# Similarity-softmax residual followed by a group-routed mixture-of-experts layer

A Trainium2 kernel in raw Bass, and a series of changes to it. Each change is traced through the code, then its result is given.

The kernel normalises 1024 tokens in eight 128-row tiles, multiplies them with a projected context, normalises the similarities, and adds a gated softmax to `x`. It then normalises again, picks four experts per token from two of four groups, and runs two shared slices and sixteen experts over each half of 512 tokens, which gives 36 steps in `each_step`. Products of the feed-forward part use high and low parts of the operands; those of the weights and activations are held in two buffers selected by `par`, and `down` sums into `acc_ps`. Each engine has one hand-written queue, and the eight PSUM banks are used again for several stages. Only semaphores order the queues, through increments such as `act_done`, `acthi_done` and `down_done` and waits on their counts.

## The inputs

The reference program's inputs, by name, type and shape:

~~~text
x: float32 [4, 256, 256]
ctx_512: float32 [4, 256, 64]
g_xattn: float32 [1]
g_ffn: float32 [1]
L0_xattn_W_k: float32 [64, 64]
L0_xattn_b_k: float32 [64]
L0_xattn_ln_gamma: float32 [256]
L0_xattn_ln_beta: float32 [256]
L0_ffn_gate_weight: float32 [16, 256]
L0_ffn_e_score_correction_bias: float32 [16]
L0_ffn_gate_w: float32 [16, 128, 256]
L0_ffn_up_w: float32 [16, 128, 256]
L0_ffn_down_w: float32 [16, 256, 128]
L0_ffn_sh_gate_w: float32 [256, 256]
L0_ffn_sh_up_w: float32 [256, 256]
L0_ffn_sh_down_w: float32 [256, 256]
~~~

## The kernel

This version passes the check below.

~~~python
from contextlib import ExitStack
import concourse.bass as bass
from concourse import mybir
F32 = mybir.dt.float32
F32R = mybir.dt.float32r
ALU = mybir.AluOpType
ACT = mybir.ActivationFunctionType
AX = mybir.AxisListType
P = 128
B, S, D = 4, 256, 256
CD = 64
E, FE = 16, 128
FS = 256
GROUPS, TOPK_GROUPS, TOPK = 4, 2, 4
ROUTED_SCALE = 2.5
NT = B * S // P
HALF = 4
HTOK = HALF * P
C = D // P
NSH = FS // P
NF = NSH + E
WCOL = 2 * C * P + D
GU = 2 * C * P
SIM_SCALE = float(D) ** -0.5
LN_EPS, SIM_EPS = 1e-5, 1e-6
PEN = float(2.0 ** 127)
OUT_OF_GROUP = -PEN / 2
WEIGHTED_LAST = (NSH, NSH + 1)
V_GAMMA, V_BETA, V_BIAS, V_GATES = 0, S, 2 * S, 2 * S + E
VROW = 2 * S + E + 2
def build(nc, x, ctxw, vecs, route_w, w_packed, out):
    x_v = x.rearrange("(t p) d -> p t d", p=P)
    out_v = out.rearrange("(t p) d -> p t d", p=P)
    w_v = w_packed.rearrange("n p c -> p n c")
    weight_rows = nc.dram_tensor("weight_rows", (2 * E, HTOK), F32, kind="Internal").ap()
    with ExitStack() as ctx:
        def sb(name, shape, dt=F32):
            return ctx.enter_context(nc.sbuf_tensor(name, shape, dt))
        def sem(name):
            return ctx.enter_context(nc.semaphore(name))
        bank = [ctx.enter_context(nc.psum_tensor(f"bank{i}", [P, 512], F32)) for i in range(8)]
        gate_ps, up_ps = bank[0:2], bank[2:4]
        acc_ps = [bank[4:6], bank[6:8]]
        kv_ps, kvT_ps = bank[4], [bank[5], bank[6], bank[5], bank[5]]
        lnT_ps = [bank[0], bank[1], bank[6], bank[7]]
        qT_ps = [bank[2], bank[3], bank[6], bank[7]]
        sim_ps = [bank[0], bank[1], bank[6], bank[7]]
        hT_ps = [bank[2], bank[3], bank[6], bank[7]]
        logitT_ps, logit_ps = [bank[4], bank[6]], [bank[5], bank[7]]
        first_row_ps = bank[6]
        ident = sb("ident", [P, P])
        before = sb("before", [P, GROUPS, GROUPS])
        zeros = sb("zeros", [P, HTOK], F32R)
        half_neg = sb("half_neg", [P, 2])
        vec = sb("vec", [P, VROW])
        gamma, beta = vec[:, V_GAMMA:V_GAMMA + S], vec[:, V_BETA:V_BETA + S]
        gamma_scaled = sb("gamma_scaled", [P, S])
        gates = sb("gates", [P, 2])
        cw = sb("cw", [CD + 1, B * S + CD])
        gw = sb("gw", [P, C, E])
        gw_parts = sb("gw_parts", [P, C, 2 * E], F32R)
        kv = sb("kv", [P, NT, CD])
        kvT = sb("kvT", [CD, B * S])
        xs = sb("xs", [P, NT, D])
        ln = sb("ln", [P, NT, D])
        lnT = sb("lnT", [P, B, C, S])
        qT = sb("qT", [CD, B, S])
        centred = sb("centred", [P, NT, S])
        logit = sb("logit", [P, NT, S])
        prob = sb("prob", [P, NT, S])
        x1 = sb("x1", [P, NT, D])
        hid = ln
        hT_hi = sb("hT_hi", [P, 2, C, HTOK], F32R)
        hT_lo = sb("hT_lo", [P, 2, C, HTOK], F32R)
        stats = sb("stats", [P, 3, NT, 6])
        meanvar = sb("meanvar", [P, 3, NT, 2])
        var_eps = sb("var_eps", [P, 3, NT])
        rstd = sb("rstd", [P, 3, NT])
        shift = sb("shift", [P, HALF])
        neg_max = sb("neg_max", [P, NT])
        exp_sum = sb("exp_sum", [P, NT])
        exp_rec = sb("exp_rec", [P, NT])
        attn_scale = sb("attn_scale", [P, NT])
        logitT = sb("logitT", [2 * E, 2, HTOK])
        route_logit = sb("route_logit", [P, 2, HALF, E])
        inv_score = sb("inv_score", [P, 2, HALF, E])
        score = sb("score", [P, NT, E])
        choice = sb("choice", [P, HALF, E])
        pairs = sb("pairs", [P, HALF * GROUPS, 6])
        gscore = sb("gscore", [P, HALF, GROUPS])
        beats = sb("beats", [P, HALF, GROUPS * GROUPS])
        ties = sb("ties", [P, HALF, GROUPS * GROUPS])
        rank = sb("rank", [P, HALF * GROUPS])
        masked = sb("masked", [P, HALF, E])
        top8 = sb("top8", [P, HALF, 8])
        replaced = sb("replaced", [P, HALF, E])
        picked = sb("picked", [P, HALF, E])
        pick_w = sb("pick_w", [P, HALF, E])
        w_sum = sb("w_sum", [P, HALF])
        w_rec = sb("w_rec", [P, HALF])
        w_tok = sb("w_tok", [P, 2, E, HALF])
        w_blk = sb("w_blk", [P, 2, E * HALF])
        w_raw = sb("w_raw", [P, NF, WCOL])
        w_hi, w_lo = sb("w_hi", [P, 2, WCOL], F32R), sb("w_lo", [P, 2, WCOL], F32R)
        w_row = sb("w_row", [P, 2, HTOK])
        silu_g = sb("silu_g", [P, 2, HTOK])
        weighted = sb("weighted", [P, 2, HTOK])
        act_f = sb("act_f", [P, 2, HTOK])
        act_hi, act_lo = sb("act_hi", [P, 2, HTOK], F32R), sb("act_lo", [P, 2, HTOK], F32R)
        x_in = [sem(f"x_in{b}") for b in range(B)]
        ctxw_in, vec_in, gw_in = sem("ctxw_in"), sem("vec_in"), sem("gw_in")
        w_in = [sem(f"w_in{i}") for i in range(2)]
        row_in = [sem(f"row_in{i}") for i in range(2)]
        rows_out = [sem(f"rows_out{c}") for c in range(2)]
        out_done = sem("out_done")
        ident_ready, consts_ready = sem("ident_ready"), sem("consts_ready")
        gates_ready, zeros_ready, warm_done = sem("gates_ready"), sem("zeros_ready"), sem("warm_done")
        kv_done, kvT_done = sem("kv_done"), sem("kvT_done")
        kv_ready, kvT_ready = sem("kv_ready"), sem("kvT_ready")
        dve_order = sem("dve_order")
        var_ready, rstd_ready = sem("var_ready"), sem("rstd_ready")
        def per_batch(name):
            return [sem(f"{name}{b}") for b in range(B)]
        ln_ready, lnT_done, lnT_ready = per_batch("ln_ready"), per_batch("lnT_done"), per_batch("lnT_ready")
        qT_done, qT_ready = per_batch("qT_done"), per_batch("qT_ready")
        sim_done, sim_read = per_batch("sim_done"), per_batch("sim_read")
        logits_ready, scale_ready, x1_ready = per_batch("logits_ready"), per_batch("scale_ready"), per_batch("x1_ready")
        max_ready, exp_ready = per_batch("max_ready"), per_batch("exp_ready")
        hid_ready, hT_done = per_batch("hid_ready"), per_batch("hT_done")
        hThi_ready, hTlo_ready = per_batch("hThi_ready"), per_batch("hTlo_ready")
        scaled_ready, gamma_ready, shift_ready = sem("scaled_ready"), sem("gamma_ready"), sem("shift_ready")
        gwhi_ready, gwlo_ready = sem("gwhi_ready"), sem("gwlo_ready")
        logitT_done, logitT_ready = sem("logitT_done"), sem("logitT_ready")
        logit_done, route_logit_ready, score_ready = sem("logit_done"), sem("route_logit_ready"), sem("score_ready")
        weights_ready, blk_ready, first_row_done = sem("weights_ready"), sem("blk_ready"), sem("first_row_done")
        hi_gu, hi_d = sem("hi_gu"), sem("hi_d")
        lo_gu, lo_d = sem("lo_gu"), sem("lo_d")
        gate_done, up_done, down_done = sem("gate_done"), sem("up_done"), sem("down_done")
        silu_done, weighted_done = sem("silu_done"), sem("weighted_done")
        act_done, acthi_done, actlo_done = sem("act_done"), sem("acthi_done"), sem("actlo_done")
        res_ready = sem("res_ready")
        block = ctx.enter_context(nc.Block())
        def tiles(b):
            return (2 * b, 2 * b + 1)
        def batch_cols(b):
            return slice(b % 2 * S, (b % 2 + 1) * S)
        def spans(first):
            return (slice(0, S), slice(S, HTOK)) if first == 2 * NF - 1 else (slice(0, HTOK),)
        def summed(b):
            return NF if b < 2 else 2 * NF - 2 + b
        def each_step(eng, step, between):
            def straight(first, last):
                for k in range(first, last):
                    step(k, k % 2, k)
                    for piece in between.get(k, ()):
                        piece()
            def loop(first, last):
                with eng.Fori(first // 2, last // 2) as j:
                    for s in range(2):
                        step(2 * j + s, s, first)
            straight(0, NF + 2)
            loop(NF + 2, 2 * NF - 2)
            straight(2 * NF - 2, 2 * NF)
        @block.sync
        def _(sp):
            def load_slice(n, par):
                sp.dma_start(w_raw[:, bass.ds(n, 1), :], w_v[:, bass.ds(n, 1), :]).then_inc(w_in[par], 16)
            def load_row(row, par):
                sp.dma_start(w_row[:, par, :], weight_rows[bass.ds(row, 1), :].partition_broadcast(P)
                             .rearrange("p o t -> p (o t)")).then_inc(row_in[par], 16)
            def write_rows(h):
                sp.wait_ge(blk_ready, h + 1)
                rows = weight_rows[h * E:(h + 1) * E, :].rearrange("(c n) (t q k) -> c q (n t) k", c=2, q=4, k=32)
                for c in range(2):
                    sp.dma_start(rows[c], w_blk[:, h, 32 * c:32 * c + 32]).then_inc(rows_out[c], 16)
            for b in range(B):
                sp.dma_start(xs[:, 2 * b:2 * b + 2, :], x_v[:, 2 * b:2 * b + 2, :]).then_inc(x_in[b], 16)
            ahead = 8
            for n in range(ahead):
                if n >= 2:
                    sp.wait_ge(w_in[n % 2], 16 * (n // 2))
                load_slice(n, n % 2)
            write_rows(0)
            sp.wait_ge(rows_out[0], 16)
            load_row(1, 1)
            sp.wait_ge(rows_out[1], 16)
            with sp.Fori(ahead // 2, NF // 2) as j:
                for s in range(2):
                    sp.wait_ge(w_in[s], 16 * j)
                    load_slice(2 * j + s, s)
                    sp.wait_ge(act_done, 2 * j + (s + 1 - ahead + NSH))
                    load_row(2 * j + (s + 2 - ahead), s)
            with sp.Fori(NF // 2, NF // 2 + (E - 2 - (NF - ahead)) // 2) as j:
                for s in range(2):
                    sp.wait_ge(act_done, 2 * j + (s + 1 - ahead + NSH))
                    load_row(2 * j + (s + 2 - ahead), s)
            write_rows(1)
            for c in range(2):
                sp.wait_ge(rows_out[c], 32)
            with sp.Fori(E // 2, E) as j:
                for s in range(2):
                    sp.wait_ge(act_done, 2 * j + (s - 1 + 2 * NSH))
                    load_row(2 * j + s, s)
            for b in range(B):
                sp.wait_ge(res_ready, b + 1)
                sp.dma_start(out_v[:, 2 * b:2 * b + 2, :], x1[:, 2 * b:2 * b + 2, :]).then_inc(out_done, 16)
            sp.wait_ge(out_done, 16 * B)
        @block.gpsimd
        def _(pool):
            nc.gpsimd.memset(half_neg[:], -0.5).then_inc(consts_ready, 1)
            nc.gpsimd.memset(ident[:], 0.0).then_inc(ident_ready, 1)
            pool.wait_ge(ident_ready, 1)
            nc.gpsimd.affine_select(out=ident[:], in_=ident[:], compare_op=ALU.not_equal, fill=1.0,
                                    base=0, pattern=[[-1, P]], channel_multiplier=1).then_inc(ident_ready, 1)
            nc.gpsimd.memset(before[:], 0.0).then_inc(consts_ready, 1)
            pool.wait_ge(consts_ready, 2)
            for g in range(GROUPS):
                nc.gpsimd.memset(before[:, g, g:g + 1], 0.5 - TOPK_GROUPS).then_inc(consts_ready, 1)
                if g >= 1:
                    nc.gpsimd.memset(before[:, g, 0:g], 1.0).then_inc(consts_ready, 1)
            roots = [0]
            def root(layer, b):
                roots[0] += 1
                pool.wait_ge(var_ready, roots[0])
                t = slice(2 * b, 2 * b + 2)
                nc.gpsimd.tensor_tensor(rstd[:, layer, t], var_eps[:, layer, t], half_neg[:], ALU.pow)\
                  .then_inc(rstd_ready, 1)
            def low(k, n, par, cols, high, done):
                pool.wait_ge(high, k + 1)
                nc.gpsimd.tensor_tensor(w_lo[:, par, cols], w_raw[:, bass.ds(n, 1), cols].rearrange("p o c -> p (o c)"),
                                        w_hi[:, par, cols].bitcast(F32), ALU.subtract).then_inc(done, 1)
            def low_gu(k, n, par):
                low(k, n, par, slice(0, GU), hi_gu, lo_gu)
            def low_d(k, n, par):
                low(k, n, par, slice(GU, WCOL), hi_d, lo_d)
            def step(k, par, first):
                base = 0 if first + 2 < NF else NF
                if first + 2 < 2 * NF:
                    low_gu(k + 2, k + (2 - base), par)
                base = 0 if first + 1 < NF else NF
                if first + 1 < 2 * NF:
                    low_d(k + 1, k + (1 - base), 1 - par)
            for b in range(B):
                root(0, b)
            pool.wait_ge(gwhi_ready, 1)
            nc.gpsimd.tensor_tensor(gw_parts[:, :, E:2 * E], gw[:], gw_parts[:, :, 0:E].bitcast(F32), ALU.subtract)\
              .then_inc(gwlo_ready, 1)
            low_gu(0, 0, 0)
            root(1, 0)
            root(1, 1)
            pool.wait_ge(scaled_ready, 1)
            nc.gpsimd.tensor_tensor(x1[:, 3, :], prob[:, 3, :], xs[:, 3, :], ALU.add).then_inc(x1_ready[1], 1)
            root(2, 0)
            root(2, 1)
            pool.wait_ge(hid_ready[1], 2)
            low_d(0, 0, 0)
            low_gu(1, 1, 1)
            root(1, 2)
            each_step(pool, step, {2: [lambda: root(1, 3)], 8: [lambda: root(2, 2)], 10: [lambda: root(2, 3)]})
        @block.scalar
        def _(act):
            act.dma_start(cw[:], ctxw).then_inc(ctxw_in, 16)
            act.dma_start(vec[:], vecs.partition_broadcast(P).rearrange("p o v -> p (o v)")).then_inc(vec_in, 16)
            act.dma_start(gw[:], route_w.rearrange("(c p) e -> p c e", p=P)).then_inc(gw_in, 16)
            def high(n, par, cols, done):
                nc.scalar.copy(w_hi[:, par, cols], w_raw[:, bass.ds(n, 1), cols].rearrange("p o c -> p (o c)"))\
                  .then_inc(done, 1)
            def high_gu(k, n, par, landed, free=True):
                if landed is not None:
                    act.wait_ge(w_in[par], landed)
                if free:
                    act.wait_ge(up_done, k - 1)
                high(n, par, slice(0, GU), hi_gu)
            def high_d(k, n, par, free=True):
                if free:
                    act.wait_ge(down_done, k - 1)
                high(n, par, slice(GU, WCOL), hi_d)
            def kvT_copy(b):
                act.wait_ge(kvT_done, b + 1)
                nc.scalar.copy(kvT[:, b * S:(b + 1) * S], kvT_ps[b][0:CD, batch_cols(b)]).then_inc(kvT_ready, 1)
            def kv_copy(h):
                act.wait_ge(kv_done, h + 1)
                nc.scalar.copy(kv[:, HALF * h:HALF * h + HALF, :].rearrange("p t d -> p (t d)"),
                               kv_ps[:, 0:HALF * CD]).then_inc(kv_ready, 1)
            def ln_copy(b):
                act.wait_ge(lnT_done[b], 1)
                nc.scalar.copy(lnT[:, b, :, :].rearrange("p c t -> p (c t)"), lnT_ps[b][:, :])\
                  .then_inc(lnT_ready[b], 1)
            def q_copy(b):
                act.wait_ge(qT_done[b], 1)
                nc.scalar.copy(qT[:, b, :], qT_ps[b][0:CD, 0:S]).then_inc(qT_ready[b], 1)
            def softmax_exp(b):
                act.wait_ge(max_ready[b], 1)
                for t in tiles(b):
                    nc.scalar.activation(prob[:, t, :], logit[:, t, :], ACT.Exp, bias=neg_max[:, t:t + 1],
                                         accum_out=exp_sum[:, t:t + 1]).then_inc(exp_ready[b], 1)
            def hidden_high(b):
                act.wait_ge(hT_done[b], 1)
                nc.scalar.copy(hT_hi[:, b // 2, :, b % 2 * S:(b % 2 + 1) * S],
                               hT_ps[b][:, :].rearrange("p (c t) -> p c t", c=C)).then_inc(hThi_ready[b], 1)
            def logitT_copy(h):
                act.wait_ge(logitT_done, h + 1)
                nc.scalar.copy(logitT[:, h, :], logitT_ps[h][0:2 * E, :]).then_inc(logitT_ready, 1)
            def logit_exp(h):
                act.wait_ge(route_logit_ready, h + 1)
                nc.scalar.activation(inv_score[:, h, :, :], route_logit[:, h, :, :], ACT.Exp, scale=-1.0)\
                  .then_inc(score_ready, 1)
            def step(k, par, first):
                act.wait_ge(gate_done, k + 1)
                if first >= 2:
                    act.wait_ge(act_done, k - 1)
                nc.scalar.activation(silu_g[:, par, :], gate_ps[par][:, :], ACT.Silu).then_inc(silu_done, 1)
                if first in table_change:
                    table_change[first]()
                base = 0 if first + 2 < NF else NF
                if first + 2 < 2 * NF:
                    high_gu(k + 2, k + (2 - base), par, None if base else 8 * (k + (2 - par)) + 16)
                if first >= 2:
                    act.wait_ge(down_done, k - 1)
                for s, toks in enumerate(spans(first)):
                    act.wait_ge(act_done, k + (s + 1))
                    nc.scalar.copy(act_hi[:, par, toks], act_f[:, par, toks]).then_inc(acthi_done, 1)
                base = 0 if first + 1 < NF else NF
                if first + 1 < 2 * NF:
                    high_d(k + 1, k + (1 - base), 1 - par, first >= 1)
            table_change = {6: lambda: (softmax_exp(2), softmax_exp(3)), 15: lambda: logit_exp(1)}
            kv_copy(0)
            kvT_copy(0)
            kvT_copy(1)
            act.wait_ge(vec_in, 16)
            nc.scalar.activation(gates[:], vec[:, V_GATES:V_GATES + 2], ACT.Tanh).then_inc(gates_ready, 1)
            nc.scalar.activation(gamma_scaled[:], gamma, ACT.Copy, scale=SIM_SCALE).then_inc(gamma_ready, 1)
            act.wait_ge(gw_in, 16)
            nc.scalar.copy(gw_parts[:, :, 0:E], gw[:]).then_inc(gwhi_ready, 1)
            ln_copy(0)
            ln_copy(1)
            q_copy(0)
            high_gu(0, 0, 0, 16, False)
            q_copy(1)
            act.wait_ge(shift_ready, 1)
            for t in range(HALF, NT):
                nc.scalar.activation(ln[:, t, :], xs[:, t, :], ACT.Identity, scale=rstd[:, 0, t:t + 1],
                                     bias=shift[:, t - HALF:t - HALF + 1]).then_inc(ln_ready[t // 2], 1)
            kv_copy(1)
            kvT_copy(2)
            softmax_exp(0)
            ln_copy(2)
            kvT_copy(3)
            ln_copy(3)
            softmax_exp(1)
            q_copy(2)
            q_copy(3)
            act.wait_ge(scale_ready[1], 1)
            nc.scalar.activation(prob[:, 3, :], prob[:, 3, :], ACT.Copy, scale=attn_scale[:, 3:4])\
              .then_inc(scaled_ready, 1)
            high_d(0, 0, 0, False)
            high_gu(1, 1, 1, 16, False)
            hidden_high(0)
            hidden_high(1)
            logitT_copy(0)
            logit_exp(0)
            each_step(act, step, {
                12: [lambda: hidden_high(2), lambda: hidden_high(3)],
                13: [lambda: logitT_copy(1)],
            })
        @block.vector
        def _(dve):
            order = [0]
            def mark(ins):
                order[0] += 1
                ins.then_inc(dve_order, 1)
                return order[0]
            def link(ins):
                dve.wait_ge(dve_order, mark(ins))
            def mean_var(layer, b, source, scale2, eps):
                marks = [mark(nc.vector.bn_stats(stats[:, layer, t, :], source(t))) for t in tiles(b)]
                for t, stats_done in zip(tiles(b), marks):
                    dve.wait_ge(dve_order, stats_done)
                    ins = nc.vector.bn_aggr(meanvar[:, layer, t, :], stats[:, layer, t, :])
                link(ins)
                ts = slice(2 * b, 2 * b + 2)
                nc.vector.tensor_scalar(var_eps[:, layer, ts], meanvar[:, layer, ts, 1], scale2, eps,
                                        ALU.mult, ALU.add).then_inc(var_ready, 1)
            def normalise(layer, b, n_root, source, dst, ready):
                dve.wait_ge(rstd_ready, n_root)
                for t in tiles(b):
                    nc.vector.tensor_scalar(dst[:, t, :], source[:, t, :], meanvar[:, layer, t, 0:1],
                                            rstd[:, layer, t:t + 1], ALU.subtract, ALU.mult).then_inc(ready[b], 1)
            def x_stats(b):
                dve.wait_ge(x_in[b], 16)
                mean_var(0, b, lambda t: xs[:, t, :], 1.0, LN_EPS)
            def sim_of(b, t):
                return sim_ps[b][:, (t % 2) * S:(t % 2 + 1) * S]
            def sim_stats(b):
                dve.wait_ge(sim_done[b], 1)
                mean_var(1, b, lambda t: sim_of(b, t), SIM_SCALE ** 2, SIM_EPS)
            def sim_centre(b):
                for t in tiles(b):
                    nc.vector.scalar_tensor_tensor(centred[:, t, :], sim_of(b, t), meanvar[:, 1, t, 0:1], gamma_scaled[:],
                                                   ALU.subtract, ALU.mult).then_inc(sim_read[b], 1)
            def sim_logits(b, n_root):
                dve.wait_ge(rstd_ready, n_root)
                dve.wait_ge(sim_read[b], 2)
                for t in tiles(b):
                    ins = nc.vector.scalar_tensor_tensor(logit[:, t, :], centred[:, t, :], rstd[:, 1, t:t + 1], beta,
                                                         ALU.mult, ALU.add)
                link(ins)
                ts = slice(2 * b, 2 * b + 2)
                nc.vector.tensor_reduce(neg_max[:, ts], logit[:, ts, :], AX.X, ALU.max, negate=True)\
                  .then_inc(max_ready[b], 1)
            def attention_scale(b):
                ts = slice(2 * b, 2 * b + 2)
                dve.wait_ge(exp_ready[b], 2)
                link(nc.vector.reciprocal(exp_rec[:, ts], exp_sum[:, ts]))
                nc.vector.tensor_scalar(attn_scale[:, ts], exp_rec[:, ts], gates[:, 0:1], None, ALU.mult)\
                  .then_inc(scale_ready[b], 1)
            def residual(b, ts=None):
                dve.wait_ge(scale_ready[b], 1)
                for t in ts or tiles(b):
                    nc.vector.scalar_tensor_tensor(x1[:, t, :], prob[:, t, :], attn_scale[:, t:t + 1], xs[:, t, :],
                                                   ALU.mult, ALU.add).then_inc(x1_ready[b], 1)
            def x1_stats(b):
                dve.wait_ge(x1_ready[b], 2)
                mean_var(2, b, lambda t: x1[:, t, :], 1.0, LN_EPS)
            def hidden_low(b):
                dve.wait_ge(hThi_ready[b], 1)
                cols = slice(b % 2 * S, (b % 2 + 1) * S)
                nc.vector.tensor_tensor(hT_lo[:, b // 2, :, cols], hT_ps[b][:, :].rearrange("p (c t) -> p c t", c=C),
                                        hT_hi[:, b // 2, :, cols].bitcast(F32), ALU.subtract)\
                  .then_inc(hTlo_ready[b], 1)
            def step(k, par, first):
                dve.wait_ge(silu_done, k + 1)
                gated = silu_g
                late = first in WEIGHTED_LAST
                if not late and not (first < NSH or NF <= first < NF + NSH):
                    routed = k + (1 - NSH if first < NF else 1 - 2 * NSH)
                    dve.wait_ge(row_in[par], 8 * (routed - (1 - par)))
                    nc.vector.tensor_tensor(weighted[:, par, :], silu_g[:, par, :], w_row[:, par, :], ALU.mult)\
                      .then_inc(weighted_done, 1)
                    dve.wait_ge(weighted_done, routed - len(WEIGHTED_LAST))
                    gated = weighted
                dve.wait_ge(up_done, k + 1)
                if first >= 2:
                    dve.wait_ge(actlo_done, k - 1)
                for toks in spans(first):
                    ins = nc.vector.tensor_tensor(act_f[:, par, toks], up_ps[par][:, toks], gated[:, par, toks],
                                                  ALU.mult)
                    if not late:
                        ins.then_inc(act_done, 1)
                if late:
                    link(ins)
                    if first == NSH:
                        dve.wait_ge(first_row_done, 1)
                        row = first_row_ps[:, :]
                    else:
                        dve.wait_ge(row_in[par], 16)
                        row = w_row[:, par, :]
                    ins = nc.vector.tensor_tensor(act_f[:, par, :], act_f[:, par, :], row, ALU.mult)
                    ins.then_inc(act_done, 1)
                if first >= 2:
                    dve.wait_ge(down_done, k - 1)
                for s, toks in enumerate(spans(first)):
                    dve.wait_ge(acthi_done, k + (s + 1))
                    nc.vector.tensor_tensor(act_lo[:, par, toks], act_f[:, par, toks],
                                            act_hi[:, par, toks].bitcast(F32), ALU.subtract).then_inc(actlo_done, 1)
            member = choice[:].rearrange("p t (g m) -> p (t g) m", g=GROUPS)
            def add_logits(h):
                dve.wait_ge(logit_done, h + 1)
                both = logit_ps[h][:, 0:HALF * 2 * E].rearrange("p (t r e) -> p t e r", r=2, e=E)
                nc.vector.tensor_reduce(route_logit[:, h, :, :], both, AX.X, ALU.add).then_inc(route_logit_ready, 1)
            def score_groups(h):
                dve.wait_ge(score_ready, h + 1)
                bias = vec[:, V_BIAS:V_BIAS + E].unsqueeze(1).to_broadcast([P, HALF, E])
                link(nc.vector.tensor_scalar(inv_score[:, h], inv_score[:, h], 1.0, None, ALU.add))
                link(nc.vector.reciprocal(score[:, HALF * h:HALF * h + HALF, :], inv_score[:, h]))
                link(nc.vector.tensor_tensor(choice[:], score[:, HALF * h:HALF * h + HALF, :], bias, ALU.add))
                nc.vector.tensor_tensor(pairs[:, :, 0:3], member[:, :, 0:3], member[:, :, 1:4], ALU.add)
                nc.vector.tensor_tensor(pairs[:, :, 3:5], member[:, :, 0:2], member[:, :, 2:4], ALU.add)
                link(nc.vector.tensor_tensor(pairs[:, :, 5:6], member[:, :, 0:1], member[:, :, 3:4], ALU.add))
                link(nc.vector.tensor_reduce(gscore[:].rearrange("p t g -> p (t g)"), pairs[:], AX.X, ALU.max))
            def rank_groups():
                def grid(a):
                    return a.rearrange("p t (g h) -> p t g h", g=GROUPS)
                other = gscore[:].unsqueeze(2).to_broadcast([P, HALF, GROUPS, GROUPS])
                own = gscore[:].unsqueeze(3).to_broadcast([P, HALF, GROUPS, GROUPS])
                nc.vector.tensor_tensor(grid(beats[:]), other, own, ALU.is_gt)
                link(nc.vector.tensor_tensor(grid(ties[:]), other, own, ALU.is_equal))
                earlier = before[:].rearrange("p g h -> p (g h)").unsqueeze(1).to_broadcast([P, HALF, GROUPS * GROUPS])
                link(nc.vector.tensor_tensor(ties[:], ties[:], earlier, ALU.mult))
                link(nc.vector.tensor_tensor(beats[:], beats[:], ties[:], ALU.add))
                link(nc.vector.tensor_reduce(rank[:], beats[:].rearrange("p t (g h) -> p (t g) h", g=GROUPS),
                                             AX.X, ALU.add))
            def mask_groups():
                link(nc.vector.scalar_tensor_tensor(masked[:].rearrange("p t (g m) -> p (t g) m", g=GROUPS),
                                                    rank[:].unsqueeze(2).to_broadcast([P, HALF * GROUPS, E // GROUPS]),
                                                    -PEN, member, ALU.mult, ALU.min))
                for t in range(HALF):
                    ins = nc.vector.max(top8[:, t, :], masked[:, t, :])
                link(ins)
                link(nc.vector.memset(top8[:, :, TOPK:8], OUT_OF_GROUP))
                for t in range(HALF):
                    ins = nc.vector.match_replace(replaced[:, t, :], top8[:, t, :], masked[:, t, :], OUT_OF_GROUP)
                link(ins)
            def pick_experts(h):
                link(nc.vector.tensor_tensor(picked[:], masked[:], replaced[:], ALU.not_equal))
                link(nc.vector.tensor_tensor(pick_w[:], picked[:], score[:, HALF * h:HALF * h + HALF, :], ALU.mult))
                link(nc.vector.tensor_reduce(w_sum[:], pick_w[:], AX.X, ALU.add))
                link(nc.vector.tensor_scalar(w_sum[:], w_sum[:], 1.0 / ROUTED_SCALE, 1e-20 / ROUTED_SCALE,
                                             ALU.mult, ALU.add))
                link(nc.vector.reciprocal(w_rec[:], w_sum[:]))
                ins = nc.vector.tensor_tensor(w_tok[:, h, :, :].rearrange("p e t -> p t e"), pick_w[:],
                                              w_rec[:].unsqueeze(2).to_broadcast([P, HALF, E]), ALU.mult)
                ins.then_inc(weights_ready, 1)
                dve.wait_ge(weights_ready, h + 1)
                nc.vector.transpose(w_blk[:, h, :], w_tok[:, h, :, :].rearrange("p e t -> p (e t)"))\
                  .then_inc(blk_ready, 1)
            def result(b):
                dve.wait_ge(down_done, summed(b))
                own = x1[:, 2 * b:2 * b + 2, :].rearrange("p t d -> p (t d)")
                nc.vector.scalar_tensor_tensor(own, acc_ps[b // 2][b % 2][:, :], gates[:, 1:2], own, ALU.mult, ALU.add)\
                  .then_inc(res_ready, 1)
            nc.vector.memset(zeros[:].bitcast(F32), 0.0).then_inc(zeros_ready, 1)
            x_stats(0)
            x_stats(1)
            normalise(0, 0, 1, xs, ln, ln_ready)
            normalise(0, 1, 2, xs, ln, ln_ready)
            x_stats(2)
            x_stats(3)
            dve.wait_ge(gamma_ready, 1)
            sim_stats(0)
            dve.wait_ge(rstd_ready, 4)
            nc.vector.scalar_tensor_tensor(shift[:], meanvar[:, 0, HALF:NT, 0], -1.0, rstd[:, 0, HALF:NT],
                                           ALU.mult, ALU.mult).then_inc(shift_ready, 1)
            sim_centre(0)
            sim_logits(0, 5)
            sim_stats(1)
            sim_centre(1)
            sim_logits(1, 6)
            dve.wait_ge(gates_ready, 1)
            attention_scale(0)
            residual(0)
            attention_scale(1)
            x1_stats(0)
            residual(1, (2,))
            x1_stats(1)
            normalise(2, 0, 7, x1, hid, hid_ready)
            normalise(2, 1, 8, x1, hid, hid_ready)
            hidden_low(0)
            hidden_low(1)
            sim_stats(2)
            sim_centre(2)
            dve.wait_ge(consts_ready, 2 + 2 * GROUPS - 1)
            add_logits(0)
            score_groups(0)
            each_step(dve, step, {
                0: [rank_groups, mask_groups],
                1: [lambda: pick_experts(0)],
                2: [lambda: sim_stats(3), lambda: sim_centre(3)],
                4: [lambda: sim_logits(2, 9)],
                5: [lambda: sim_logits(3, 10)],
                7: [lambda: attention_scale(2), lambda: residual(2)],
                8: [lambda: x1_stats(2)],
                9: [lambda: attention_scale(3), lambda: residual(3)],
                10: [lambda: x1_stats(3)],
                11: [lambda: normalise(2, 2, 11, x1, hid, hid_ready), lambda: normalise(2, 3, 12, x1, hid, hid_ready)],
                12: [lambda: hidden_low(2), lambda: hidden_low(3)],
                14: [lambda: add_logits(1)],
                15: [lambda: score_groups(1), rank_groups],
                16: [mask_groups],
                17: [lambda: pick_experts(1)],
                NF: [lambda: result(0), lambda: result(1)],
            })
            result(2)
            result(3)
        @block.tensor
        def _(pe):
            wk = cw[:, B * S:B * S + CD]
            def project(h):
                for t in range(HALF):
                    positions = slice((HALF * h + t) * P, (HALF * h + t + 1) * P)
                    last = nc.tensor.matmul(kv_ps[:, t * CD:(t + 1) * CD], cw[:, positions], wk,
                                            start=True, stop=True)
                last.then_inc(kv_done, 1)
            def project_transposed(b):
                nc.tensor.matmul(kvT_ps[b][0:CD, batch_cols(b)], wk, cw[:, b * S:(b + 1) * S], start=True, stop=True)\
                  .then_inc(kvT_done, 1)
            def transposes(b, dst, source, ready, done):
                for i, t in enumerate(tiles(b)):
                    pe.wait_ge(ready[b], i + 1)
                    for c in range(C):
                        last = nc.tensor.transpose(dst[b][:, c * S + i * P:c * S + (i + 1) * P],
                                                   source[:, t, c * P:(c + 1) * P], ident[:])
                last.then_inc(done[b], 1)
            def query(b):
                pe.wait_ge(lnT_ready[b], 1)
                pe.wait_ge(kv_ready, b // 2 + 1)
                for c in range(C):
                    last = nc.tensor.matmul(qT_ps[b][0:CD, 0:S], kv[:, 2 * b + c, :], lnT[:, b, c, :],
                                            start=(c == 0), stop=(c == C - 1))
                last.then_inc(qT_done[b], 1)
            def similarity(b):
                pe.wait_ge(qT_ready[b], 1)
                pe.wait_ge(kvT_ready, b + 1)
                for i in range(2):
                    last = nc.tensor.matmul(sim_ps[b][:, i * S:(i + 1) * S], qT[:, b, i * P:(i + 1) * P],
                                            kvT[:, b * S:(b + 1) * S], start=True, stop=True)
                last.then_inc(sim_done[b], 1)
            def hidden(b):
                pe.wait_ge(sim_read[b], 2)
                transposes(b, hT_ps, hid, hid_ready, hT_done)
            def route(h):
                for b in (2 * h, 2 * h + 1):
                    pe.wait_ge(hThi_ready[b], 1)
                pe.wait_ge(gwlo_ready, 1)
                pe.wait_ge(kv_ready, 2)
                pe.wait_ge(kvT_ready, B)
                if h == 1:
                    pe.wait_ge(hTlo_ready[2], 1)
                    pe.wait_ge(hTlo_ready[3], 1)
                moving = [(c, m) for m in (hT_hi, hT_lo) for c in range(C)]
                for i, (c, m) in enumerate(moving):
                    if i == C:
                        for b in (2 * h, 2 * h + 1):
                            pe.wait_ge(hTlo_ready[b], 1)
                    last = nc.tensor.matmul(logitT_ps[h][0:2 * E, :], gw_parts[:, c, :], m[:, h, c, :],
                                            start=(i == 0), stop=(i == len(moving) - 1))
                last.then_inc(logitT_done, 1)
            def route_back(h):
                pe.wait_ge(logitT_ready, h + 1)
                for t in range(HALF):
                    last = nc.tensor.transpose(logit_ps[h][:, t * 2 * E:(t + 1) * 2 * E],
                                               logitT[:, h, t * P:(t + 1) * P], ident[0:2 * E, 0:2 * E])
                last.then_inc(logit_done, 1)
            def first_row():
                pe.wait_ge(weights_ready, 1)
                pe.wait_ge(sim_read[2], 2)
                for t in range(HALF):
                    last = nc.tensor.transpose(first_row_ps[:, t * P:(t + 1) * P],
                                               w_tok[:, 0, 0, t:t + 1].to_broadcast([P, P]), ident[:])
                last.then_inc(first_row_done, 1)
            def product(k, dst, w0, moving, par, midway=None):
                parts = [(w_hi, c, m) for c in range(C) for m in moving[c]]
                parts += [(w_lo, c, moving[c][0]) for c in range(C)]
                for i, (w, c, m) in enumerate(parts):
                    if midway is not None and i == len(parts) // 2:
                        midway()
                    if w is w_lo:
                        pe.wait_ge(lo_gu, k + 1)
                    last = nc.tensor.matmul(dst, w[:, par, w0 + c * P:w0 + (c + 1) * P], m, start=i == 0,
                                            stop=i == len(parts) - 1, skip_group_check=True)
                return last
            def first_gate(b):
                pe.wait_ge(hi_gu, 1)
                pe.wait_ge(lo_gu, 1)
                pe.wait_ge(hThi_ready[b], 1)
                for i, (w, m) in enumerate(((w_hi, hT_hi), (w_lo, hT_hi), (w_hi, hT_lo))):
                    if m is hT_lo:
                        pe.wait_ge(hTlo_ready[b], 1)
                    for c in range(C):
                        last = nc.tensor.matmul(gate_ps[0][:, batch_cols(b)], w[:, 0, c * P:(c + 1) * P],
                                                m[:, 0, c, batch_cols(b)], start=i == c == 0,
                                                stop=i == 2 and c == C - 1, skip_group_check=True)
                return last
            def gate_up(k, par, half, first):
                pe.wait_ge(hi_gu, k + 1)
                moving = [(hT_hi[:, half, c, :], hT_lo[:, half, c, :]) for c in range(C)]
                if first >= 2:
                    pe.wait_ge(silu_done, k - 1)
                if first == 0:
                    first_gate(1).then_inc(gate_done, 1)
                    route_back(0)
                else:
                    midway = first_row if first == NSH + 1 else None
                    product(k, gate_ps[par][:, :], 0, moving, par, midway).then_inc(gate_done, 1)
                if first >= 2:
                    pe.wait_ge(act_done, k - 1)
                product(k, up_ps[par][:, :], C * P, moving, par).then_inc(up_done, 1)
            def down(k, par, half, start, token_spans=spans(0)):
                pe.wait_ge(hi_d, k + 1)
                pe.wait_ge(lo_d, k + 1)
                for s, toks in enumerate(token_spans):
                    pe.wait_ge(acthi_done, k + (s + 1))
                    for i, (w, m) in enumerate(((w_hi, act_hi), (w_lo, act_hi), (w_hi, act_lo))):
                        if m is act_lo:
                            pe.wait_ge(actlo_done, k + (s + 1))
                        for t in range(toks.start // P, toks.stop // P):
                            dst = acc_ps[half][t // 2][:, t % 2 * D:(t % 2 + 1) * D]
                            last = nc.tensor.matmul(dst, m[:, par, t * P:(t + 1) * P], w[:, par, GU:WCOL],
                                                    start=start and i == 0 and t % 2 == 0, stop=i == 2, skip_group_check=True)
                    last.then_inc(down_done, 1)
            def step(k, par, first):
                gate_up(k, par, int(first >= NF), first)
                if first == 1:
                    pe.wait_ge(score_ready, 1)
                if first == NF + 1:
                    pe.wait_ge(score_ready, 2)
                if first >= 1:
                    down(k - 1, 1 - par, int(first - 1 >= NF), first - 1 in (0, NF))
            def keep_warm(n):
                for i in range(n):
                    last = nc.tensor.matmul(bank[5][:, :], zeros[:, 0:P], zeros[:], start=True, stop=True)
                last.then_inc(warm_done, 1)
            pe.wait_ge(zeros_ready, 1)
            keep_warm(10)
            pe.wait_ge(ctxw_in, 16)
            project(0)
            project_transposed(0)
            project_transposed(1)
            pe.wait_ge(ident_ready, 2)
            transposes(0, lnT_ps, ln, ln_ready, lnT_done)
            transposes(1, lnT_ps, ln, ln_ready, lnT_done)
            query(0)
            similarity(0)
            query(1)
            similarity(1)
            pe.wait_ge(kv_ready, 1)
            project(1)
            for b in (2, 3):
                pe.wait_ge(kvT_ready, b)
                project_transposed(b)
                transposes(b, lnT_ps, ln, ln_ready, lnT_done)
            for b in (2, 3):
                query(b)
            for b in (2, 3):
                similarity(b)
            keep_warm(6)
            hidden(0)
            hidden(1)
            first_gate(0)
            route(0)
            each_step(pe, step, {
                12: [lambda: hidden(2), lambda: hidden(3)],
                13: [lambda: route(1)],
                14: [lambda: route_back(1)],
            })
            down(2 * NF - 1, 1, 1, False, spans(2 * NF - 1))
def kernel(x, ctx_512, g_xattn, g_ffn, L0_xattn_W_k, L0_xattn_b_k, L0_xattn_ln_gamma, L0_xattn_ln_beta,
           L0_ffn_gate_weight, L0_ffn_e_score_correction_bias, L0_ffn_gate_w, L0_ffn_up_w, L0_ffn_down_w,
           L0_ffn_sh_gate_w, L0_ffn_sh_up_w, L0_ffn_sh_down_w):
    import numpy as np
    import concourse.bacc as bacc
    from concourse.bass_utils import run_bass_kernel_spmd as run
    def arr(a):
        return np.asarray(a)
    def slices(gate, up, down):
        n = gate.shape[0]
        parts = [w.transpose(0, 2, 1).reshape(n, C, P, P).transpose(0, 2, 1, 3).reshape(n, P, C * P)
                 for w in (gate, up)]
        return np.concatenate(parts + [down.transpose(0, 2, 1)], axis=2)
    tokens = B * S
    ctxT = arr(ctx_512).reshape(tokens, CD).T
    ones = np.ones((1, tokens), np.float32)
    wk = np.concatenate([arr(L0_xattn_W_k).T, arr(L0_xattn_b_k).reshape(1, CD)], axis=0)
    sh = slices(arr(L0_ffn_sh_gate_w).reshape(NSH, P, D), arr(L0_ffn_sh_up_w).reshape(NSH, P, D),
                arr(L0_ffn_sh_down_w).reshape(D, NSH, P).transpose(1, 0, 2))
    arrays = {
        "x_in": arr(x).reshape(tokens, D),
        "ctxw_in": np.concatenate([np.concatenate([ctxT, ones], axis=0), wk], axis=1),
        "vecs_in": np.concatenate([arr(a).reshape(-1) for a in (
            L0_xattn_ln_gamma, L0_xattn_ln_beta, L0_ffn_e_score_correction_bias, g_xattn, g_ffn)]).reshape(1, -1),
        "route_in": arr(L0_ffn_gate_weight).T,
        "w_in": np.concatenate([sh, slices(arr(L0_ffn_gate_w), arr(L0_ffn_up_w), arr(L0_ffn_down_w))], axis=0),
    }
    arrays = {k: np.ascontiguousarray(v) for k, v in arrays.items()}
    nc = bacc.Bacc("TRN2", target_bir_lowering=False, num_devices=1)
    args = [nc.dram_tensor(k, v.shape, F32, kind="ExternalInput").ap() for k, v in arrays.items()]
    out = nc.dram_tensor("out", (tokens, D), F32, kind="ExternalOutput").ap()
    build(nc, *args, out)
    r = run(nc, [arrays], core_ids=[0])
    return r.results[0]["out"].reshape(B, S, D)
~~~

## The check

Each version is built for the chip and then run in the instruction-level simulator with its race detector on. The run must end, and the outputs must be finite and agree with the reference within bounds. A version can fail by a data race (a PSUM bank conflict among them), a semaphore race, a deadlock, NaN or inf, wrong values, a read of memory that it has not written, or a refusal by the build. The simulator fills memory that was never written with NaN and refuses most reads of bytes that still belong to an earlier tile.

## Change 1, to the kernel above

~~~diff
--- before.py
+++ after.py
@@ -41,7 +41,7 @@
         bank = [ctx.enter_context(nc.psum_tensor(f"bank{i}", [P, 512], F32)) for i in range(8)]
         gate_ps, up_ps = bank[0:2], bank[2:4]
         acc_ps = [bank[4:6], bank[6:8]]
-        kv_ps, kvT_ps = bank[4], [bank[5], bank[6], bank[5], bank[5]]
+        kv_ps, kvT_ps = bank[4], bank[5]
         lnT_ps = [bank[0], bank[1], bank[6], bank[7]]
         qT_ps = [bank[2], bank[3], bank[6], bank[7]]
         sim_ps = [bank[0], bank[1], bank[6], bank[7]]
@@ -245,14 +245,13 @@
             pool.wait_ge(gwhi_ready, 1)
             nc.gpsimd.tensor_tensor(gw_parts[:, :, E:2 * E], gw[:], gw_parts[:, :, 0:E].bitcast(F32), ALU.subtract)\
               .then_inc(gwlo_ready, 1)
-            low_gu(0, 0, 0)
             root(1, 0)
             root(1, 1)
+            low_gu(0, 0, 0)
             pool.wait_ge(scaled_ready, 1)
             nc.gpsimd.tensor_tensor(x1[:, 3, :], prob[:, 3, :], xs[:, 3, :], ALU.add).then_inc(x1_ready[1], 1)
             root(2, 0)
             root(2, 1)
-            pool.wait_ge(hid_ready[1], 2)
             low_d(0, 0, 0)
             low_gu(1, 1, 1)
             root(1, 2)
@@ -277,7 +276,7 @@
                 high(n, par, slice(GU, WCOL), hi_d)
             def kvT_copy(b):
                 act.wait_ge(kvT_done, b + 1)
-                nc.scalar.copy(kvT[:, b * S:(b + 1) * S], kvT_ps[b][0:CD, batch_cols(b)]).then_inc(kvT_ready, 1)
+                nc.scalar.copy(kvT[:, b * S:(b + 1) * S], kvT_ps[0:CD, batch_cols(b)]).then_inc(kvT_ready, 1)
             def kv_copy(h):
                 act.wait_ge(kv_done, h + 1)
                 nc.scalar.copy(kv[:, HALF * h:HALF * h + HALF, :].rearrange("p t d -> p (t d)"),
@@ -315,33 +314,28 @@
                 base = 0 if first + 2 < NF else NF
                 if first + 2 < 2 * NF:
                     high_gu(k + 2, k + (2 - base), par, None if base else 8 * (k + (2 - par)) + 16)
-                if first >= 2:
-                    act.wait_ge(down_done, k - 1)
-                for s, toks in enumerate(spans(first)):
-                    act.wait_ge(act_done, k + (s + 1))
-                    nc.scalar.copy(act_hi[:, par, toks], act_f[:, par, toks]).then_inc(acthi_done, 1)
                 base = 0 if first + 1 < NF else NF
                 if first + 1 < 2 * NF:
                     high_d(k + 1, k + (1 - base), 1 - par, first >= 1)
             table_change = {6: lambda: (softmax_exp(2), softmax_exp(3)), 15: lambda: logit_exp(1)}
-            kv_copy(0)
-            kvT_copy(0)
-            kvT_copy(1)
             act.wait_ge(vec_in, 16)
             nc.scalar.activation(gates[:], vec[:, V_GATES:V_GATES + 2], ACT.Tanh).then_inc(gates_ready, 1)
             nc.scalar.activation(gamma_scaled[:], gamma, ACT.Copy, scale=SIM_SCALE).then_inc(gamma_ready, 1)
             act.wait_ge(gw_in, 16)
             nc.scalar.copy(gw_parts[:, :, 0:E], gw[:]).then_inc(gwhi_ready, 1)
+            kv_copy(0)
             ln_copy(0)
+            kvT_copy(0)
+            q_copy(0)
             ln_copy(1)
-            q_copy(0)
-            high_gu(0, 0, 0, 16, False)
+            kvT_copy(1)
             q_copy(1)
             act.wait_ge(shift_ready, 1)
             for t in range(HALF, NT):
                 nc.scalar.activation(ln[:, t, :], xs[:, t, :], ACT.Identity, scale=rstd[:, 0, t:t + 1],
                                      bias=shift[:, t - HALF:t - HALF + 1]).then_inc(ln_ready[t // 2], 1)
             kv_copy(1)
+            high_gu(0, 0, 0, 16, False)
             kvT_copy(2)
             softmax_exp(0)
             ln_copy(2)
@@ -460,6 +454,9 @@
                 if first >= 2:
                     dve.wait_ge(down_done, k - 1)
                 for s, toks in enumerate(spans(first)):
+                    dve.wait_ge(act_done, k + (s + 1))
+                    nc.vector.tensor_copy(act_hi[:, par, toks], act_f[:, par, toks]).then_inc(acthi_done, 1)
+                for s, toks in enumerate(spans(first)):
                     dve.wait_ge(acthi_done, k + (s + 1))
                     nc.vector.tensor_tensor(act_lo[:, par, toks], act_f[:, par, toks],
                                             act_hi[:, par, toks].bitcast(F32), ALU.subtract).then_inc(actlo_done, 1)
@@ -521,8 +518,8 @@
                   .then_inc(res_ready, 1)
             nc.vector.memset(zeros[:].bitcast(F32), 0.0).then_inc(zeros_ready, 1)
             x_stats(0)
+            normalise(0, 0, 1, xs, ln, ln_ready)
             x_stats(1)
-            normalise(0, 0, 1, xs, ln, ln_ready)
             normalise(0, 1, 2, xs, ln, ln_ready)
             x_stats(2)
             x_stats(3)
@@ -582,7 +579,7 @@
                                             start=True, stop=True)
                 last.then_inc(kv_done, 1)
             def project_transposed(b):
-                nc.tensor.matmul(kvT_ps[b][0:CD, batch_cols(b)], wk, cw[:, b * S:(b + 1) * S], start=True, stop=True)\
+                nc.tensor.matmul(kvT_ps[0:CD, batch_cols(b)], wk, cw[:, b * S:(b + 1) * S], start=True, stop=True)\
                   .then_inc(kvT_done, 1)
             def transposes(b, dst, source, ready, done):
                 for i, t in enumerate(tiles(b)):
@@ -700,17 +697,16 @@
                 for i in range(n):
                     last = nc.tensor.matmul(bank[5][:, :], zeros[:, 0:P], zeros[:], start=True, stop=True)
                 last.then_inc(warm_done, 1)
-            pe.wait_ge(zeros_ready, 1)
-            keep_warm(10)
             pe.wait_ge(ctxw_in, 16)
             project(0)
-            project_transposed(0)
-            project_transposed(1)
             pe.wait_ge(ident_ready, 2)
             transposes(0, lnT_ps, ln, ln_ready, lnT_done)
+            project_transposed(0)
+            query(0)
             transposes(1, lnT_ps, ln, ln_ready, lnT_done)
-            query(0)
             similarity(0)
+            pe.wait_ge(kvT_ready, 1)
+            project_transposed(1)
             query(1)
             similarity(1)
             pe.wait_ge(kv_ready, 1)
@@ -723,6 +719,7 @@
                 query(b)
             for b in (2, 3):
                 similarity(b)
+            pe.wait_ge(zeros_ready, 1)
             keep_warm(6)
             hidden(0)
             hidden(1)
~~~

This change puts every `kvT_ps` projection in `bank[5]`, reorders the start-up work on several engines, drops the first `keep_warm`, and moves the `act_hi` copy from the scalar to the vector engine. Two things are to be checked: whether the tensor and scalar queues order every reuse of `bank[5]` through `kvT_ready` without a circular wait, and whether `act_hi` is rewritten only after `down` has read it.

After three operations that need only DMA data, the scalar queue runs `kv_copy(0)`, `ln_copy(0)`, `kvT_copy(0)`, `q_copy(0)`, `ln_copy(1)`, `kvT_copy(1)`, `q_copy(1)`. On the tensor queue, `query(0)` needs `kv_ready` 1 and `lnT_ready[0]`, `similarity(0)` needs `qT_ready[0]` and `kvT_ready` 1, and `query(1)` needs `lnT_ready[1]`. From the scalar queue each producer asks only for copies standing earlier, and `ln_ready` of batches 0 and 1 needs no scalar work, so no circle forms. `root(1, 0)` and `root(1, 1)` now precede `low_gu(0, 0, 0)`, so they do not wait for the later `high_gu`. The writes of `bank[5]` for b = 1, 2, 3 each follow a wait for `kvT_ready` of b, and `keep_warm(6)` follows `similarity(3)`, which waits for 4.

The vector `tensor_copy` is now the only writer of `act_hi`. Step k reuses the buffer of step k - 2 after `dve.wait_ge(down_done, k - 1)`. Each earlier `down` raises `down_done` once on its last matmul, and matmuls complete in program order, so `down(k - 2)` has finished reading. `acthi_done` still rises once per span.

Verdict: it passes the check.

Result: the version passed the check.

## Change 2, on top of change 1

~~~diff
--- before.py
+++ after.py
@@ -318,17 +318,18 @@
                 if first + 1 < 2 * NF:
                     high_d(k + 1, k + (1 - base), 1 - par, first >= 1)
             table_change = {6: lambda: (softmax_exp(2), softmax_exp(3)), 15: lambda: logit_exp(1)}
+            kv_copy(0)
+            kvT_copy(0)
+            kvT_copy(1)
             act.wait_ge(vec_in, 16)
             nc.scalar.activation(gates[:], vec[:, V_GATES:V_GATES + 2], ACT.Tanh).then_inc(gates_ready, 1)
             nc.scalar.activation(gamma_scaled[:], gamma, ACT.Copy, scale=SIM_SCALE).then_inc(gamma_ready, 1)
             act.wait_ge(gw_in, 16)
             nc.scalar.copy(gw_parts[:, :, 0:E], gw[:]).then_inc(gwhi_ready, 1)
-            kv_copy(0)
             ln_copy(0)
-            kvT_copy(0)
+            ln_copy(1)
             q_copy(0)
-            ln_copy(1)
-            kvT_copy(1)
+            high_gu(0, 0, 0, 16, False)
             q_copy(1)
             act.wait_ge(shift_ready, 1)
             for t in range(HALF, NT):
~~~

This change moves `kv_copy(0)` and both early `kvT_copy` calls to the head of the scalar queue's compute work, puts `ln_copy(1)` ahead of `q_copy(0)`, and inserts a `high_gu(0, 0, 0, 16, False)` before `q_copy(1)`. Two things are to be checked: whether `kvT_done` can reach 2 before `ln_copy(0)` has run, and whether `hi_gu` rises exactly once per weight slice.

`kvT_copy(1)` waits for `kvT_done` at 2 and now stands third in the scalar queue's compute work, ahead of `ln_copy(0)`. The second increment of `kvT_done` comes from `project_transposed(1)`. On the tensor queue of the version it starts from, that call stands behind `query(0)`, `transposes(1, ...)` and `similarity(0)`. `query(0)` waits for `lnT_ready[0]` at 1, and only `ln_copy(0)` raises it.

The circle is closed. After `project(0)`, `transposes(0, ...)` and `project_transposed(0)`, `kvT_done` is 1 and the tensor queue stops at `lnT_ready[0]`. The scalar queue has finished `kv_copy(0)` and `kvT_copy(0)` and stops at `kvT_done` 2, so `ln_copy(0)` is never issued. The `gw_parts` copy sits behind the same wait, so gpsimd stops at `gwhi_ready` as well.

`high_gu(0, 0, 0, 16, False)` now occurs twice, before `q_copy(1)` and still after `kv_copy(1)`. `hi_gu` would rise twice for slice 0 and run one ahead of every later wait. Both calls lie behind `kvT_copy(1)`, so this second fault is never reached and the queues deadlock.

Verdict: it deadlocks.

Result: the version deadlocked.

~~~text
DeadlockException: Deadlock detected!
simulate(): machine quiescent with 29 timeline(s) still parked — deadlock:
  core 0 I-1318: parked on SemWait { wait: SyncWait { sync_type: semaphore, id: 134, ant_name: Some("lnT_ready0"), wait_mode: sem_ge_imm, wait_value: Some(1), wait_reg: None }, receive_overhead_ns: 12 }
  core 0 I-225: parked on SemWait { wait: SyncWait { sync_type: semaphore, id: 193, ant_name: Some("gwhi_ready"), wait_mode: sem_ge_imm, wait_value: Some(1), wait_reg: None }, receive_overhead_ns: 35 }
  core 0 I-227: parked on DeviceAcquire { device: Engine { engine: Pool, component: WAIT_STAGE }, role: OTHER, parts: DeviceParts { mask: 65535, mode: 0 } }
  core 0 I-229: parked on DeviceAcquire { device: Engine { engine: Pool, component: WAIT_STAGE }, role: OTHER, parts: DeviceParts { mask: 65535, mode: 0 } }
[cut]
~~~

## Change 3, to the kernel above

~~~diff
--- before.py
+++ after.py
@@ -460,6 +460,9 @@
                 if first >= 2:
                     dve.wait_ge(down_done, k - 1)
                 for s, toks in enumerate(spans(first)):
+                    dve.wait_ge(act_done, k + (s + 1))
+                    nc.vector.tensor_copy(act_hi[:, par, toks], act_f[:, par, toks]).then_inc(acthi_done, 1)
+                for s, toks in enumerate(spans(first)):
                     dve.wait_ge(acthi_done, k + (s + 1))
                     nc.vector.tensor_tensor(act_lo[:, par, toks], act_f[:, par, toks],
                                             act_hi[:, par, toks].bitcast(F32), ALU.subtract).then_inc(actlo_done, 1)
~~~

This change adds to the vector engine's `step` a `tensor_copy` from `act_f` to `act_hi` that increments `acthi_done`, and leaves the scalar engine's `step` as printed. Two things are to be checked: whether `acthi_done` counts one increment per span, as the waits in `down` and the `act_lo` subtraction assume, and whether all writes and reads of `act_hi` are ordered across the engines.

The scalar `step` still runs `nc.scalar.copy(act_hi[:, par, toks], ...)` with `.then_inc(acthi_done, 1)`, and the added vector line performs the same write and the same increment. Step 0 has one span, so `acthi_done` reaches 2 there, while `down(0)` and the subtraction wait for 1 and `down(1)` waits for 2. The count is two per span, and `down(1)` could pass its wait on the increments of step 0 alone.

The two writes meet earlier than that. In step 0 the vector product into `act_f` raises `act_done` to 1. Both copies wait for exactly that value, and both write all 512 columns of `act_hi[:, 0, :]`. The waits under `if first >= 2` do not apply. Before its copy the scalar queue also waits for `gate_done`, `w_in[0]` and `up_done`, none of which the `tensor_copy` raises, and it never waits for `acthi_done`. The last count the vector queue has taken from the scalar engine is `silu_done` 1, which precedes the scalar copy. Nothing orders the two writes of `act_hi`, a data race in step 0.

Verdict: it fails with a data race.

Result: the version failed with a data race.

~~~text
RaceCondition: Single-core race (core 0)
WRITE(act_hi) without proper synchronization with prior op WRITE(act_hi) which is DVE instruction #86, but this WRITE is only synchronized with DVE instructions through #85.
Prior Instruction I-915 : DVE TensorCopy wait:S[act_done]>=1 out=[dt.float32r@act_hi_set:[[1024, 128], [1, 512]]] in=[dt.float32@act_f_set:[[1024, 128], [1, 512]]]  update:S[acthi_done]++1
Current Instruction I-458 : ACT TensorCopy wait:S[act_done]>=1 out=[dt.float32r@act_hi_set:[[1024, 128], [1, 512]]] in=[dt.float32@act_f_set:[[1024, 128], [1, 512]]]  update:S[acthi_done]++1
Prior Instruction Traceback:
  File
~~~

## Change 4, to the kernel above

~~~diff
--- before.py
+++ after.py
@@ -138,7 +138,8 @@
         gate_done, up_done, down_done = sem("gate_done"), sem("up_done"), sem("down_done")
         silu_done, weighted_done = sem("silu_done"), sem("weighted_done")
         act_done, acthi_done, actlo_done = sem("act_done"), sem("acthi_done"), sem("actlo_done")
-        res_ready = sem("res_ready")
+        ffn0_ready, ffn1_ready = sem("ffn0_ready"), sem("ffn1_ready")
+        fin_done, res_ready = sem("fin_done"), sem("res_ready")
         block = ctx.enter_context(nc.Block())
         def tiles(b):
             return (2 * b, 2 * b + 1)
@@ -147,7 +148,7 @@
         def spans(first):
             return (slice(0, S), slice(S, HTOK)) if first == 2 * NF - 1 else (slice(0, HTOK),)
         def summed(b):
-            return NF if b < 2 else 2 * NF - 2 + b
+            return NF if b < 2 else 2 * NF + 1
         def each_step(eng, step, between):
             def straight(first, last):
                 for k in range(first, last):
~~~

This change declares the semaphores `ffn0_ready`, `ffn1_ready` and `fin_done`, and makes `summed(b)` return `2 * NF + 1` for both batches of the second half. Two things are to be checked: whether `down_done` reaches `2 * NF + 1` by the end of the last `down`, and whether the kernel's semaphores, with the three new ones, fit those the core offers.

`NF` is 18, so `summed(2)` and `summed(3)` are now 37, while batches 0 and 1 keep 18. `down` raises `down_done` once per entry of `token_spans`. Every tensor `step` with `first >= 1` calls `down(k - 1, ...)` with the default single span. Over k = 1 to 35, the loop's steps included, that gives 35 increments. The closing `down(2 * NF - 1, 1, 1, False, spans(2 * NF - 1))` has two spans and gives two more, so the count ends at 37.

The vector queue reaches `result(2)` only after its own step 35, which waits for `acthi_done` 37 and raises `actlo_done` to 37, the largest values the last `down` asks for. That `down` therefore never depends on `result(2)` or `result(3)`, and the longer wait closes no circle.

The printed declarations make 116 semaphores: 48 from twelve `per_batch` lists before the hidden-state ones, 16 from those, and 52 others. Three more make 119. The Trainium skill's page "Trainium Architecture — The Big Picture" gives a NeuronCore 256; some of the 256 on the core are reserved, and the 119 still fit. The new names take part in no wait.

Verdict: it passes the check.

Result: the version passed the check.

## Change 5, on top of change 1

~~~diff
--- before.py
+++ after.py
@@ -697,16 +697,17 @@
                 for i in range(n):
                     last = nc.tensor.matmul(bank[5][:, :], zeros[:, 0:P], zeros[:], start=True, stop=True)
                 last.then_inc(warm_done, 1)
+            pe.wait_ge(zeros_ready, 1)
+            keep_warm(10)
             pe.wait_ge(ctxw_in, 16)
             project(0)
+            project_transposed(0)
+            project_transposed(1)
             pe.wait_ge(ident_ready, 2)
             transposes(0, lnT_ps, ln, ln_ready, lnT_done)
-            project_transposed(0)
+            transposes(1, lnT_ps, ln, ln_ready, lnT_done)
             query(0)
-            transposes(1, lnT_ps, ln, ln_ready, lnT_done)
             similarity(0)
-            pe.wait_ge(kvT_ready, 1)
-            project_transposed(1)
             query(1)
             similarity(1)
             pe.wait_ge(kv_ready, 1)
@@ -719,7 +720,6 @@
                 query(b)
             for b in (2, 3):
                 similarity(b)
-            pe.wait_ge(zeros_ready, 1)
             keep_warm(6)
             hidden(0)
             hidden(1)
~~~

This change restores the opening `keep_warm(10)` and issues both early `project_transposed` calls and both early `transposes` calls before `query(0)`, without the `kvT_ready` wait before `project_transposed(1)`. Two things are to be checked: whether `kvT_copy(0)` reads `bank[5]` only after `project_transposed(1)` has finished writing there, and whether the new tensor order and the scalar order of `ln_copy`, `kvT_copy` and `q_copy` contain no circular wait.

The tensor queue now writes `bank[5]` in `keep_warm(10)`, `project_transposed(0)` and `project_transposed(1)`, and only then runs `transposes(0, ...)`. `kvT_copy(0)` itself waits just for `kvT_done` 1, which the first projection satisfies. In front of it on the scalar queue stands `ln_copy(0)`, which waits for `lnT_done[0]`, raised by the last transpose of batch 0. The Trainium skill's page "TensorE: Matmul & The Clock Gate" states that matmuls start and complete in program order, and a transpose is a matmul. So when `kvT_copy(0)` is issued, both projections have ended. The next write, `project_transposed(2)`, waits for `kvT_ready` 2, after both copies.

`transposes(0, ...)` and `transposes(1, ...)` wait for `ln_ready`, which rests on the vector statistics and `root(0, 0)` and `root(0, 1)`, with no scalar work. `query(0)` needs `kv_copy(0)` and `ln_copy(0)`. `similarity(0)` needs `kvT_copy(0)` and `q_copy(0)`. `query(1)` needs `ln_copy(1)`, whose `lnT_done[1]` is raised before `query(0)`. `kvT_copy(1)` finds `kvT_done` at 2. Each of these waits points backwards. `zeros_ready` comes from the vector engine's first instruction and also covers `keep_warm(6)`.

Verdict: it passes the check.

Result: the version passed the check.

## Change 6, on top of change 4

~~~diff
--- before.py
+++ after.py
@@ -48,6 +48,7 @@
         hT_ps = [bank[2], bank[3], bank[6], bank[7]]
         logitT_ps, logit_ps = [bank[4], bank[6]], [bank[5], bank[7]]
         first_row_ps = bank[6]
+        fin_ps = [bank[4], bank[5], bank[0], bank[1]]
         ident = sb("ident", [P, P])
         before = sb("before", [P, GROUPS, GROUPS])
         zeros = sb("zeros", [P, HTOK], F32R)
@@ -107,6 +108,7 @@
         weighted = sb("weighted", [P, 2, HTOK])
         act_f = sb("act_f", [P, 2, HTOK])
         act_hi, act_lo = sb("act_hi", [P, 2, HTOK], F32R), sb("act_lo", [P, 2, HTOK], F32R)
+        ffnT = sb("ffnT", [P, 2, C, HTOK])
         x_in = [sem(f"x_in{b}") for b in range(B)]
         ctxw_in, vec_in, gw_in = sem("ctxw_in"), sem("vec_in"), sem("gw_in")
         w_in = [sem(f"w_in{i}") for i in range(2)]
@@ -316,14 +318,13 @@
                 base = 0 if first + 2 < NF else NF
                 if first + 2 < 2 * NF:
                     high_gu(k + 2, k + (2 - base), par, None if base else 8 * (k + (2 - par)) + 16)
-                if first >= 2:
-                    act.wait_ge(down_done, k - 1)
-                for s, toks in enumerate(spans(first)):
-                    act.wait_ge(act_done, k + (s + 1))
-                    nc.scalar.copy(act_hi[:, par, toks], act_f[:, par, toks]).then_inc(acthi_done, 1)
                 base = 0 if first + 1 < NF else NF
                 if first + 1 < 2 * NF:
                     high_d(k + 1, k + (1 - base), 1 - par, first >= 1)
+            def ffn_copy(b):
+                act.wait_ge(down_done, summed(b))
+                nc.scalar.copy(ffnT[:, b // 2, 0, batch_cols(b)], acc_ps[b // 2][0][:, batch_cols(b)])\
+                  .then_inc(ffn0_ready, 1)
             table_change = {6: lambda: (softmax_exp(2), softmax_exp(3)), 15: lambda: logit_exp(1)}
             kv_copy(0)
             kvT_copy(0)
@@ -363,7 +364,10 @@
             each_step(act, step, {
                 12: [lambda: hidden_high(2), lambda: hidden_high(3)],
                 13: [lambda: logitT_copy(1)],
+                NF: [lambda: ffn_copy(0), lambda: ffn_copy(1)],
             })
+            ffn_copy(2)
+            ffn_copy(3)
         @block.vector
         def _(dve):
             order = [0]
@@ -460,6 +464,9 @@
                     ins.then_inc(act_done, 1)
                 if first >= 2:
                     dve.wait_ge(down_done, k - 1)
+                for s, toks in enumerate(spans(first)):
+                    dve.wait_ge(act_done, k + (s + 1))
+                    nc.vector.tensor_copy(act_hi[:, par, toks], act_f[:, par, toks]).then_inc(acthi_done, 1)
                 for s, toks in enumerate(spans(first)):
                     dve.wait_ge(acthi_done, k + (s + 1))
                     nc.vector.tensor_tensor(act_lo[:, par, toks], act_f[:, par, toks],
@@ -684,10 +691,10 @@
                     for i, (w, m) in enumerate(((w_hi, act_hi), (w_lo, act_hi), (w_hi, act_lo))):
                         if m is act_lo:
                             pe.wait_ge(actlo_done, k + (s + 1))
-                        for t in range(toks.start // P, toks.stop // P):
-                            dst = acc_ps[half][t // 2][:, t % 2 * D:(t % 2 + 1) * D]
-                            last = nc.tensor.matmul(dst, m[:, par, t * P:(t + 1) * P], w[:, par, GU:WCOL],
-                                                    start=start and i == 0 and t % 2 == 0, stop=i == 2, skip_group_check=True)
+                        for c in range(C):
+                            cols = slice(GU + c * P, GU + (c + 1) * P)
+                            last = nc.tensor.matmul(acc_ps[half][c][:, toks], w[:, par, cols], m[:, par, toks],
+                                                    start=start and i == 0, stop=i == 2, skip_group_check=True)
                     last.then_inc(down_done, 1)
             def step(k, par, first):
                 gate_up(k, par, int(first >= NF), first)
@@ -697,6 +704,18 @@
                     pe.wait_ge(score_ready, 2)
                 if first >= 1:
                     down(k - 1, 1 - par, int(first - 1 >= NF), first - 1 in (0, NF))
+            def finish(b):
+                copied = 2 if b < 2 else b + 1
+                pe.wait_ge(ffn0_ready, copied)
+                pe.wait_ge(ffn1_ready, copied)
+                if b >= 2:
+                    pe.wait_ge(silu_done, 2 * NF - 3 + b)
+                for i in range(2):
+                    for c in range(C):
+                        tok = slice((b % 2 * 2 + i) * P, (b % 2 * 2 + i + 1) * P)
+                        last = nc.tensor.transpose(fin_ps[b][:, i * D + c * P:i * D + (c + 1) * P],
+                                                   ffnT[:, b // 2, c, tok], ident[:])
+                last.then_inc(fin_done, 1)
             def keep_warm(n):
                 for i in range(n):
                     last = nc.tensor.matmul(bank[5][:, :], zeros[:, 0:P], zeros[:], start=True, stop=True)
@@ -733,8 +752,11 @@
                 12: [lambda: hidden(2), lambda: hidden(3)],
                 13: [lambda: route(1)],
                 14: [lambda: route_back(1)],
+                NF + 1: [lambda: finish(0), lambda: finish(1)],
             })
             down(2 * NF - 1, 1, 1, False, spans(2 * NF - 1))
+            finish(2)
+            finish(3)
 def kernel(x, ctx_512, g_xattn, g_ffn, L0_xattn_W_k, L0_xattn_b_k, L0_xattn_ln_gamma, L0_xattn_ln_beta,
            L0_ffn_gate_weight, L0_ffn_e_score_correction_bias, L0_ffn_gate_w, L0_ffn_up_w, L0_ffn_down_w,
            L0_ffn_sh_gate_w, L0_ffn_sh_up_w, L0_ffn_sh_down_w):
~~~

This change makes `down` accumulate feature-major, adds `ffn_copy` into `ffnT` and `finish` transposes into `fin_ps`, and moves the `act_hi` copy to the vector engine. Two things are to be checked: whether `ffn1_ready` is raised, and `ffnT`'s second block written, before each `finish` proceeds, and whether `result` reads a bank whose layout matches `x1` once its data is complete.

`ffn1_ready` is declared and appears in `pe.wait_ge(ffn1_ready, copied)`, and no instruction increments it. `ffn_copy` writes only block 0 of `ffnT` and raises `ffn0_ready`. `finish(0)` asks for 2, so the tensor queue would stop there after step 19.

`result(0)` still waits for `down_done` 18 and reads `acc_ps[0][0]`, which is `bank[4]`. `down(17)` completes that sum, but `down` now puts 128 features on the partitions and tokens in the columns, while `x1` has tokens on the partitions. The layouts differ.

The first clash is over that bank. After its step 18 the scalar queue runs `ffn_copy(0)` and `ffn_copy(1)`, both reading `bank[4]` after `down_done` 18. The vector queue runs `result(0)` after its step 18 on the same wait. The vector engine has taken `silu_done` 19, raised before those copies; only the tensor queue waits for `ffn0_ready`, and only sync for `res_ready`. The Trainium skill's page "PSUM — Partial Sum Buffer" counts two engines reading one bank and quadrant together as a collision. This stands at step 18, ahead of the stop in `finish(0)` and of any output comparison.

Verdict: it fails with a data race.

Result: the version failed with a data race.

~~~text
PsumBankConflict: PSUM bank conflict (core 0): DVE READ(bank4) and the earlier Activation READ(bank4) both use PSUM bank 4, partitions 0-31, and nothing orders them: the earlier instruction is Activation instruction #103 and engine DVE is only synchronized with Activation instructions through #99. Two engines may not access one 2048-byte PSUM bank within the same 32-partition quadrant at the same time, reads included and whether or not their bytes overlap (here partitions 0-127 on Activation and 0-127 on DVE): the bank is one single-ported RAM per partition and the hardware does not arbitrate. On trn2 the NEFF runs to completion and NRT reports TRAINIUM_NC_ERROR_TYPE_PSUM_COLLISION (NRT_EXEC_COMPLETED_WITH_ERR, code 1004), a colliding read can return corrupted data and a colliding Activation or DVE write is mostly dropped; measured for every pairing of a PE write, an Activation read or write and a DVE read or write in one block, clean across quadrants and across banks. Order the two with a semaphore wait, or put them on different banks. (neuron-cc's scheduler fences such pairs, in a pass concourse does not run; Tile serializes the accesses to each PSUM bank.)
[cut]
~~~
